# A change to a kernel

A Trainium2 kernel in raw Bass. Each change is traced through the code before it is run; then its result is given, and at the end why.

## The inputs

From the reference program:

~~~python
kernel_name = 'mk_flamingo_gated_d1_seqx_r2_bcf1f4'
~~~

The reference program's inputs, by name, type and shape:

~~~text
x: float32 [2, 1024, 2048]
ctx_4096: float32 [2, 2048, 2048]
g_xattn: float32 [1]
g_ffn: float32 [1]
L0_xattn_x1_scale: float32 [1]
L0_xattn_x1_zp: float32 [1]
L0_xattn_x2_scale: float32 [1]
L0_xattn_x2_zp: float32 [1]
L0_ffn_base_W: float32 [2048, 2048]
L0_ffn_router_W: float32 [8, 2048]
L0_ffn_lora_A: float32 [8, 2048, 16]
L0_ffn_lora_B: float32 [8, 16, 2048]
~~~

## The kernel

This version passes the check below. Parts that the changes do not touch are left out, as marked.

~~~python
import concourse.bass as bass
from concourse import mybir
from contextlib import ExitStack
F32 = mybir.dt.float32
F32R = mybir.dt.float32r
BF16 = mybir.dt.bfloat16
F16 = mybir.dt.float16
U8 = mybir.dt.uint8
ALU = mybir.AluOpType
ACT = mybir.ActivationFunctionType
AX = mybir.AxisListType
P = 128
D = 2048
TOK = 2048
K = D // P
NW = 512
NB = D // NW
GT = 512
G = TOK // GT
M = GT // P
TILES = G * M
ITS = G * NB
E, R = 8, 16
ER = E * R
AR = ER + E
TOP_K = 2
SCALING = 2.0
EPS = 1e-5
MID = 128.0
PK = 4
CP = K // PK
CTX_STEP = {0: 1, 1: 2, 2: 3, 5: 4, 6: 5, 7: 6, 8: 7}
WK = 2
WP = K // WK
WG = NB * WP
RING = 4
LEAD = 2 * RING
CHAIN_B = 50
KIB = 1024
class Chain:
    def __init__(self, eng, sem, base=0):
        self.eng, self.sem, self.base, self.n = eng, sem, base, 0
    def __call__(self, ins):
        self.n += 1
        ins.then_inc(self.sem, 1)
        self.eng.wait_ge(self.sem, self.base + self.n)
def build(nc, x, ctx, wt, ar, lb, scal, x1s, out):
    es = ExitStack()
    with es:
        top = nc.sbuf_base
        def at(name, off, shape, dt):
            return nc.alloc_sbuf_tensor_at(name, shape, dt, offset=off)
        def psum(name, shape, dt):
            return es.enter_context(nc.psum_tensor(name, shape, dt))
        def sem(name):
            return es.enter_context(nc.semaphore(name))
# ... lines 57 to 60 left out
        CTX = AT1 + 16 * KIB
        CST = CTX + 64 * KIB
        SMALL = CST + 20 * KIB
        LAST = SMALL + 21 * KIB
        xg = [at("x_group_even", XG0, [P, M, D], F32), at("x_group_odd", XG1, [P, M, D], F32)]
        aT = [at("aT_even", AT0, [P, K, GT], BF16), at("aT_odd", AT1, [P, K, GT], BF16)]
        ctxq = at("ctx_quant", CTX, [P, NB, K, NW], BF16)
        cst = [at(f"ctx_stage{s}", CST + 8 * KIB * s, [P, PK, NW], F32) for s in range(2)]
        cu8 = [at(f"ctx_u8_{s}", CST + 16 * KIB + 2 * KIB * s, [P, PK, NW], U8) for s in range(2)]
        anat = at("a_rows", SMALL, [P, D], BF16)
        xu8 = at("x_u8", SMALL + 4 * KIB, [P, D], U8)
        csum = at("ctx_part_sums", SMALL + 6 * KIB, [P, NB, NW], F16)
        half = at("ctx_half_sums", SMALL + 10 * KIB, [P, 2, NW], F16)
        quart = at("ctx_quarter_sums", SMALL + 12 * KIB, [P, NW], F16)
        colb = [at(f"col_term{s}", SMALL + 13 * KIB + 2 * KIB * s, [P, NW], F32) for s in range(2)]
        yev = [at(f"y_evac{s}", SMALL + 17 * KIB + 2 * KIB * s, [P, NW], F32) for s in range(2)]
# ... lines 77 to 79 left out
        hh = at("hT_hi", CTX, [P, K, GT], F32R)
        hl = at("hT_lo", CTX + 32 * KIB, [P, K, GT], F32R)
        arh = at("ar_hi", CST, [P, K, AR], F32R)
        arl = at("ar_lo", CST + 9 * KIB, [P, K, AR], F32R)
        bh = at("b_hi", AT1, [P, D], F32R)
        bl = at("b_lo", AT1 + 8 * KIB, [P, D], F32R)
        res = [at(f"residual{m}", SMALL + 2 * KIB * m, [P, NW], F32) for m in range(M)]
        mids = at("mid_scaled", SMALL + 8 * KIB, [P, M, E, R], F32)
        mth = at("midT_hi", SMALL + 10 * KIB, [P, GT], F32R)
        mtl = at("midT_lo", SMALL + 12 * KIB, [P, GT], F32R)
        mid = at("mid", SMALL + 14 * KIB, [P, M, AR], F32)
# ... lines 91 to 93 left out
        def keep(name, shape, dt, size):
            off, o[0] = o[0], o[0] + (size + 31) // 32 * 32
            return at(name, off, shape, dt)
        idf = keep("identity_f32", [P, P], F32, 512)
        idb = keep("identity_bf16", [P, P], BF16, 256)
        ones = keep("ones_f16", [P, P], F16, 256)
# ... lines 100 to 105 left out
        mv = keep("mean_var", [P, M, 2], F32, 32)
# ... lines 107 to 110 left out
        qs = keep("quant_scale_bias", [P, 4], F32, 16)
        asum = keep("a_row_sum", [P, 1], F32, 4)
        crow = keep("row_terms", [P, TILES], F32, 64)
# ... lines 114 to 120 left out
        s1, z1, s2, z2 = (sc[:, i:i + 1] for i in range(4))
        inv1, inv2, cg, d1, d2, cd1, cd2, ckd = (cst_[:, i:i + 1] for i in range(8))
        gate2 = th[:, 1:2]
        acc = [psum(f"acc{m}", [P, NW], F32) for m in range(M)]
        tpa = psum("aT_psum", [P, K, P], BF16)
        tpb = [tpa[:, 8 * s:8 * s + 8, :].rearrange("p a b -> p (a b)").bitcast(F32) for s in range(2)]
        colp = psum("col_psum", [P, NW], F32)
        s_const = sem("s_const")
# ... lines 129 to 135 left out
        qs_ready = sem("qs_ready")
        xu8_ready = sem("xu8_ready")
# ... lines 138 to 140 left out
        c_in = [sem(f"c_in{s}") for s in range(2)]
        cu8_ready = sem("cu8_ready")
        c_conv = sem("c_conv")
        block_ready = sem("block_ready")
        col_ready = sem("col_ready")
        colb_ready = sem("colb_ready")
        pool_add = sem("pool_add")
        pe_unit = sem("pe_unit")
        evac_done = sem("evac_done")
        x1_ready = sem("x1_ready")
        x1_stored = [sem(f"x1_stored{a}") for a in range(2)]
        s_chain_b = sem("s_chain_b")
# ... lines 153 to 164 left out
        ar_evac = sem("ar_evac")
# ... lines 166 to 173 left out
        out_ready = sem("out_ready")
        out_stored = [sem(f"out_stored{m}") for m in range(M)]
        def rows(t, g, m, n):
            return t[bass.ds(g * GT + m * P, P), n * NW:(n + 1) * NW]
        def w_piece(X):
            Y = X % WG
            k0, n = WK * (Y % WP), Y // WP
            return wt[k0 * P:(k0 + WK) * P, n * NW:(n + 1) * NW].rearrange("(k p) n -> p k n", p=P)
        def lead_piece(i):
            return 4 * AR if i < RING else NW
        block = es.enter_context(nc.Block())
        @block.sync
        def _(sp):
            def load_x(t):
                g, m = t // M, t % M
                if g >= 2:
                    sp.wait_ge(x1_stored[g % 2], 16 * NB * (g // 2))
                sp.dma_start(xg[g % 2][:, m, :], x[t * P:(t + 1) * P, :]).then_inc(x_in[g % 2][m], 16)
            def load_ctx(q):
                c, p = q // CP, q % CP
                b, n = c // NB, c % NB
                if q >= 2:
                    sp.wait_ge(cu8_ready, q - 1)
                src = ctx[b, p * PK * P:(p + 1) * PK * P, n * NW:(n + 1) * NW]
                sp.dma_start(cst[q % 2][:, :, :], src.rearrange("(k p) n -> p k n", p=P))\
                    .then_inc(c_in[q % 2], 16)
            def load_group(g):
                for m in range(M):
                    sp.dma_start(xg[0][:, m, :], x1s[bass.ds(g * GT + m * P, P), :])\
                        .then_inc(g_in[m], 16)
            def load_lead(i, slot):
                w = lead_piece(i)
                if i < RING:
                    src = ar[4 * i * P:4 * (i + 1) * P, :].rearrange("(k p) n -> p k n", p=P)
                    dst = wst[slot][:, 0:w].rearrange("p (k n) -> p k n", n=AR)
                else:
                    src, dst = lb[:, (i - RING) * NW:(i - RING + 1) * NW], wst[slot][:, 0:w]
                sp.dma_start(dst, src).then_inc(w_in[slot], 16)
            def load_w(X):
                sp.dma_start(wst[X % RING][:, :].rearrange("p (k n) -> p k n", n=NW), w_piece(X))\
                    .then_inc(w_in[X % RING], 16)
            def load_res(g, n):
                for m in range(M):
                    sp.dma_start(res[m][:, :], rows(x1s, g, m, n)).then_inc(r_in[m], 16)
            sp.dma_start(sc[:, :], scal).then_inc(s_const, 16)
            load_x(0)
            for p in range(CP):
                load_ctx(p)
                if p + 1 < M:
                    load_x(p + 1)
            load_x(M)
            for i in range(ITS):
                c = CTX_STEP.get(i)
                if c is not None:
                    for p in range(CP):
                        load_ctx(CP * c + p)
                if M + 1 + i < TILES:
                    load_x(M + 1 + i)
                if i == ITS - NB:
                    sp.wait_ge(x1_stored[0], 16 * NB * 2)
                    load_group(0)
                    sp.wait_ge(pe_unit, M * NB * (G - 1))
                    for r in range(RING):
                        load_lead(r, r)
# ... lines 238 to 246 left out
            def group(g, last):
                for j in range(NB):
                    for q in range(WP):
                        X = WP * j + RING + q
# ... lines 251 to 269 left out
        def _(pool):
# ... lines 271 to 273 left out
            pool.memset(tri[:, :, :], 1.0).then_inc(s_id, 1)
            pool.wait_ge(s_id, 4)
            for t in (idf, idb):
                pool.affine_select(out=t[:, :], in_=t[:, :], compare_op=ALU.not_equal, fill=1.0, base=0,
# ... lines 278 to 280 left out
            for i in range(ITS):
                g, n = i // NB, i % NB
                pool.wait_ge(colb_ready, i + 1)
                for m in range(M):
                    pool.wait_ge(xu8_ready, M * g + m + 1)
                    blk = xg[g % 2][:, m, n * NW:(n + 1) * NW]
                    pool.tensor_tensor(blk, blk, colb[i % 2][:, :], ALU.add).then_inc(pool_add, 1)
        @block.scalar
        def _(act):
            act.wait_ge(s_const, 16)
            act.activation(th[:, :], sc[:, 4:6], ACT.Tanh).then_inc(s_gate, 1)
            def std(t):
                act.wait_ge(var_ready, t + 1)
                act.activation(sd[:, 0:1], ve[:, 0:1], ACT.Sqrt).then_inc(std_ready, 1)
            def x_to_u8(t):
                act.wait_ge(qs_ready, t + 1)
                if t >= 1:
                    act.wait_ge(a_ready, t)
                act.activation(xu8[:, :], xg[(t // M) % 2][:, t % M, :], ACT.Identity,
                               scale=qs[:, 0:1], bias=qs[:, 1:2]).then_inc(xu8_ready, 1)
            def ctx_to_u8(q):
                act.wait_ge(c_in[q % 2], 16 * (q // 2 + 1))
                if q >= 2:
                    act.wait_ge(c_conv, q - 1)
                act.activation(cu8[q % 2][:, :, :], cst[q % 2][:, :, :], ACT.Identity,
                               scale=inv2, bias=z2).then_inc(cu8_ready, 1)
            def aT_copy(t):
                g, m = t // M, t % M
                act.wait_ge(tp_ready, t + 1)
                if g >= 2:
                    act.wait_ge(pe_unit, M * NB * (g - 1))
                act.activation(aT[g % 2][:, :, m * P:(m + 1) * P], tpa[:, :, :], ACT.Copy)\
                    .then_inc(aT_ready, 1)
            def evac(u):
                i, m = u // M, u % M
                t = M * (i // NB) + m
                act.wait_ge(pe_unit, u + 1)
                act.wait_ge(a_ready, t + 1)
                if u >= 2:
                    act.wait_ge(x1_ready, u - 1)
                act.activation(yev[u % 2][:, :], acc[m][:, :], ACT.Identity, scale=cg,
                               bias=crow[:, t:t + 1]).then_inc(evac_done, 1)
            def store_x1(i):
                g, n = i // NB, i % NB
                act.wait_ge(x1_ready, M * (i + 1))
                dst = x1s[g * GT:(g + 1) * GT, n * NW:(n + 1) * NW].rearrange("(m p) n -> p m n", p=P)
                act.dma_start(dst, xg[g % 2][:, :, n * NW:(n + 1) * NW]).then_inc(x1_stored[g % 2], 16)
            act.wait_ge(s_cst, 1)
            for t in range(M):
                std(t)
                x_to_u8(t)
                ctx_to_u8(t)
                aT_copy(t)
            for i in range(ITS):
                t, c = M + i, CTX_STEP.get(i)
                if i >= 1:
                    store_x1(i - 1)
                for m in range(M):
                    if c is not None:
                        ctx_to_u8(CP * c + m)
# ... lines 341 to 344 left out
                    evac(M * i + m)
                if t < TILES:
                    aT_copy(t)
                if i == ITS - NB:
                    act.wait_ge(var2_ready, 1)
                    act.activation(sd[:, :], ve[:, :], ACT.Sqrt).then_inc(std2_ready, 1)
                    for r in range(RING):
                        act.wait_ge(w_in[r], 16)
                        w = lead_piece(r)
                        act.activation(arh[:, 4 * r:4 * r + 4, :],
# ... lines 355 to 357 left out
            def w_hi(g, X, lead=LEAD):
                s = X % RING
                act.wait_ge(w_in[s], g * (16 * WG // RING) + 16 * ((lead + X) // RING + 1))
                if lead == LEAD:
                    act.wait_ge(w_used, g * WG + (X - RING + 1))
                act.activation(wh[s][:, :], wst[s][:, :], ACT.Copy).then_inc(wh_ready, 1)
            def b_hi(r):
                act.wait_ge(w_in[r], 16 * 3)
                act.activation(bh[:, r * NW:(r + 1) * NW], wst[r][:, 0:NW], ACT.Copy).then_inc(wh_ready, 1)
            def h_hi(g, k):
                act.wait_ge(t_ready, g * K + (k + 1))
                act.activation(hh[:, k, :], tpb[k % 2], ACT.Copy).then_inc(hh_ready, 1)
# ... lines 370 to 379 left out
            def group(g, last):
                act.wait_ge(lg_ready, g + 1)
                act.activation(ex[:, :, :], lg[:, :, :], ACT.Exp).then_inc(ex_ready, 1)
                for j in range(NB):
                    for q in range(WP):
# ... lines 385 to 393 left out
                        X = WP * j + RING + q
# ... lines 395 to 403 left out
        def _(dve):
# ... lines 405 to 413 left out
            link(dve.tensor_scalar(cd2, cg, d2, None, ALU.mult))
            dve.tensor_scalar(ckd, cd1, d2, float(D), ALU.mult, ALU.mult).then_inc(s_cst, 1)
            dve.wait_ge(s_cst, 1)
            def chunk_stats(chain, chunks, src):
                for c in range(D // NW):
                    chain(dve.bn_stats(chunks[:, 6 * c:6 * c + 6], src[:, c * NW:(c + 1) * NW]))
            def rstd(chain, w):
                chain(dve.reciprocal(rs[:, 0:w], sd[:, 0:w]))
                chain(dve.tensor_tensor(nt[:, 0:w], rs[:, 0:w], rs[:, 0:w], ALU.mult))
                chain(dve.tensor_tensor(nt[:, 0:w], nt[:, 0:w], ve[:, 0:w], ALU.mult))
                chain(dve.tensor_scalar(nt[:, 0:w], nt[:, 0:w], -0.5, 1.5, ALU.mult, ALU.add))
                chain(dve.tensor_tensor(rs[:, 0:w], rs[:, 0:w], nt[:, 0:w], ALU.mult))
            def x_stats(t):
                g, m = t // M, t % M
                dve.wait_ge(x_in[g % 2][m], 16 * (g // 2 + 1))
                chunk_stats(link, st[:, :], xg[g % 2][:, m, :])
                link(dve.bn_aggr(mv[:, 0, :], st[:, :]))
                dve.tensor_scalar(ve[:, 0:1], mv[:, 0, 1:2], EPS, None, ALU.add).then_inc(var_ready, 1)
            def x_scale(t):
                dve.wait_ge(std_ready, t + 1)
                rstd(link, 1)
                link(dve.tensor_scalar(qs[:, 0:1], rs[:, 0:1], inv1, None, ALU.mult))
                link(dve.tensor_scalar(qs[:, 2:3], mv[:, 0, 0:1], qs[:, 0:1], -1.0, ALU.mult, ALU.mult))
                dve.tensor_scalar(qs[:, 1:2], qs[:, 2:3], z1, None, ALU.add).then_inc(qs_ready, 1)
            def x_widen(t):
                dve.wait_ge(xu8_ready, t + 1)
                if t >= 1:
                    dve.wait_ge(tp_ready, t)
                link(dve.tensor_scalar(anat[:, :], xu8[:, :], -MID, 0.0, ALU.add, ALU.add,
                                       accum_out=asum[:, :]))
                dve.tensor_scalar(crow[:, t:t + 1], asum[:, :], cd2, ckd, ALU.mult, ALU.add)\
                    .then_inc(a_ready, 1)
            def ctx_widen(q):
                c, p = q // CP, q % CP
                n = c % NB
                dve.wait_ge(cu8_ready, q + 1)
                if c >= NB:
                    dve.wait_ge(pe_unit, M * (c + 1))
                dst = ctxq[:, n, PK * p:PK * (p + 1), :]
                dve.tensor_scalar(dst, cu8[q % 2][:, :, :], -MID, None, ALU.add).then_inc(c_conv, 1)
                dve.wait_ge(c_conv, q + 1)
                link(dve.tensor_tensor(half[:, :, :], dst[:, 0:2, :], dst[:, 2:4, :], ALU.add))
                to = csum[:, n, :] if p == 0 else quart[:, :]
                link(dve.tensor_tensor(to, half[:, 0, :], half[:, 1, :], ALU.add))
                if p:
                    ins = dve.tensor_tensor(csum[:, n, :], csum[:, n, :], quart[:, :], ALU.add)
                    if p == CP - 1:
                        ins.then_inc(block_ready, 1)
                    else:
                        link(ins)
            def col_term(i):
                dve.wait_ge(col_ready, i + 1)
                if i >= 2:
                    dve.wait_ge(pool_add, M * (i - 1))
                dve.tensor_scalar(colb[i % 2][:, :], colp[:, :], cd1, None, ALU.mult)\
                    .then_inc(colb_ready, 1)
            def x1_add(u):
                i, m = u // M, u % M
                g, n = i // NB, i % NB
                dve.wait_ge(evac_done, u + 1)
                dve.wait_ge(pool_add, u + 1)
                blk = xg[g % 2][:, m, n * NW:(n + 1) * NW]
                dve.tensor_tensor(blk, yev[u % 2][:, :], blk, ALU.add).then_inc(x1_ready, 1)
            for t in range(M):
# ... lines 478 to 480 left out
                ctx_widen(t)
            cb = Chain(dve, s_chain_b)
            def group_stats(chain, g, m):
                dve.wait_ge(g_in[m], g * 16 + 16)
                chunk_stats(chain, st2[:, m, :], xg[0][:, m, :])
            def group_mean_var(chain, m):
                chain(dve.bn_aggr(mv[:, m, :], st2[:, m, :]))
            def group_var(chain):
                dve.tensor_scalar(ve[:, :], mv[:, :, 1], EPS, None, ALU.add).then_inc(var2_ready, 1)
            def normalise(chain, m):
                blk = xg[0][:, m, :]
                ins = dve.tensor_scalar(blk, blk, mv[:, m, 0:1], rs[:, m:m + 1], ALU.subtract, ALU.mult)
                if m == M - 1:
                    ins.then_inc(xn_ready, 1)
                else:
                    chain(ins)
            for i in range(ITS):
                t, c = M + i, CTX_STEP.get(i)
                col_term(i)
                for m in range(M):
                    if c is not None:
                        ctx_widen(CP * c + m)
                    if m == 1 and t < TILES:
                        x_scale(t)
                    x1_add(M * i + m)
# ... lines 506 to 509 left out
                    if i == ITS - NB:
# ... lines 511 to 514 left out
                if i == ITS - NB + 1:
# ... lines 516 to 519 left out
                    for r in range(RING):
                        dve.wait_ge(wh_ready, r + 1)
                        w = lead_piece(r)
                        dve.tensor_tensor(arl[:, 4 * r:4 * r + 4, :],
                                          wst[r][:, 0:w].rearrange("p (k n) -> p k n", n=AR),
                                          arh[:, 4 * r:4 * r + 4, :].bitcast(F32), ALU.subtract)\
                            .then_inc(wl_ready, 1)
            def w_lo(g, X, lead=LEAD):
                s = X % RING
                dve.wait_ge(wh_ready, g * WG + (lead + X + 1))
                dve.tensor_tensor(wl[s][:, :], wst[s][:, :], wh[s][:, :].bitcast(F32), ALU.subtract)\
                    .then_inc(wl_ready, 1)
            def b_lo(r):
                dve.wait_ge(wh_ready, LEAD + r + 1)
                cols = slice(r * NW, (r + 1) * NW)
                dve.tensor_tensor(bl[:, cols], wst[r][:, 0:NW], bh[:, cols].bitcast(F32), ALU.subtract)\
                    .then_inc(wl_ready, 1)
            def h_lo(g, k):
                dve.wait_ge(hh_ready, g * K + (k + 1))
                dve.tensor_tensor(hl[:, k, :], tpb[k % 2], hh[:, k, :].bitcast(F32), ALU.subtract)\
                    .then_inc(hl_ready, 1)
# ... lines 541 to 548 left out
            def router(chain, g):
                for m in range(M):
                    dve.wait_ge(ar_done, g * M + (m + 1))
                    dve.tensor_copy(mid[:, m, :], acc[m][:, 0:AR]).then_inc(ar_evac, 1)
                dve.wait_ge(ar_evac, g * M + M)
                L = mid[:, :, ER:AR]
                chain(dve.tensor_reduce(mx[:, :], L, AX.X, ALU.max))
                dve.tensor_tensor(lg[:, :, :], L, mx[:, :].unsqueeze(2).to_broadcast([P, M, E]),
                                  ALU.subtract).then_inc(lg_ready, 1)
                for m in range(M):
                    lj = mid[:, m, ER:AR].unsqueeze(1).to_broadcast([P, E, E])
                    le = mid[:, m, ER:AR].unsqueeze(2).to_broadcast([P, E, E])
                    chain(dve.tensor_tensor(rank[:, m, :, :], lj, le, ALU.is_gt))
                    chain(dve.tensor_tensor(rankeq[:, m, :, :], lj, le, ALU.is_equal))
                    chain(dve.tensor_tensor(rankeq[:, m, :, :], rankeq[:, m, :, :], tri[:, :, :], ALU.mult))
                chain(dve.tensor_tensor(rank[:, :, :, :], rank[:, :, :, :], rankeq[:, :, :, :], ALU.add))
                chain(dve.tensor_reduce(rk[:, :, :], rank[:, :, :, :], AX.X, ALU.add))
                dve.wait_ge(ex_ready, g + 1)
                chain(dve.scalar_tensor_tensor(out=wsel[:, :, :], in0=rk[:, :, :], scalar=float(TOP_K),
                                               in1=ex[:, :, :], op0=ALU.is_lt, op1=ALU.mult))
                chain(dve.tensor_reduce(den[:, :], wsel[:, :, :], AX.X, ALU.add))
                chain(dve.reciprocal(den[:, :], den[:, :]))
                chain(dve.scalar_tensor_tensor(out=wsel[:, :, :], in0=wsel[:, :, :], scalar=SCALING,
                                               in1=den[:, :].unsqueeze(2).to_broadcast([P, M, E]),
                                               op0=ALU.mult, op1=ALU.mult))
                for m in range(M):
                    ins = dve.tensor_tensor(mids[:, m, :, :],
                                            mid[:, m, 0:ER].rearrange("p (e r) -> p e r", r=R),
                                            wsel[:, m, :].unsqueeze(2).to_broadcast([P, E, R]), ALU.mult)
                    if m == M - 1:
                        ins.then_inc(mids_ready, 1)
                    else:
                        chain(ins)
            def group(g, last):
                chain = Chain(dve, s_chain_b, g * CHAIN_B)
                router(chain, g)
                for j in range(NB):
                    for q in range(WP):
# ... lines 587 to 601 left out
                        X = WP * j + RING + q
# ... lines 603 to 608 left out
                    for m in range(M):
                        dve.wait_ge(acc_done, g * ITS + (M * j + m + 1))
                        dve.wait_ge(r_in[m], g * (16 * NB) + 16 * (j + 1))
                        dve.scalar_tensor_tensor(out=res[m][:, :], in0=acc[m][:, :], scalar=gate2,
                                                 in1=res[m][:, :], op0=ALU.mult, op1=ALU.add)\
                            .then_inc(out_ready, 1)
                assert last or chain.n == CHAIN_B, chain.n
            with dve.Fori(0, G - 1) as g:
# ... lines 617 to 619 left out
        def _(pe):
            pe.wait_ge(s_id, 7)
            def transpose_a(t):
                pe.wait_ge(a_ready, t + 1)
                if t >= 1:
                    pe.wait_ge(aT_ready, t)
                for k in range(K):
                    ins = pe.transpose(tpa[:, k, :], anat[:, k * P:(k + 1) * P], idb[:, :])
                ins.then_inc(tp_ready, 1)
            for t in range(M):
                transpose_a(t)
            for i in range(ITS):
                g, n = i // NB, i % NB
                pe.wait_ge(block_ready, NB * (g // 2) + n + 1)
                if i >= 1:
                    pe.wait_ge(colb_ready, i)
                pe.matmul(colp[:, :], ones[:, :], csum[:, n, :], start=True, stop=True).then_inc(col_ready, 1)
                for m in range(M):
                    u = M * i + m
                    pe.wait_ge(aT_ready, M * g + m + 1)
                    if i >= 1:
                        pe.wait_ge(evac_done, u - M + 1)
                    for k in range(K):
                        ins = pe.matmul(acc[m][:, :], aT[g % 2][:, k, m * P:(m + 1) * P], ctxq[:, n, k, :],
                                        start=(k == 0), stop=(k == K - 1))
                    ins.then_inc(pe_unit, 1)
                if M + i < TILES:
                    transpose_a(M + i)
            def three(out_, lh, ll, rh, rl, first, final):
                pe.matmul(out_, lh, rh, start=first, stop=False)
                pe.matmul(out_, lh, rl, start=False, stop=False)
                return pe.matmul(out_, ll, rh, start=False, stop=final)
            def transpose_h(g, k):
                if k == 0:
                    pe.wait_ge(xn_ready, g + 1)
                if not (isinstance(g, int) and k < 2):
                    pe.wait_ge(hl_ready, g * K + (k - 1))
                for m in range(M):
                    ins = pe.transpose(tpb[k % 2][:, m * P:(m + 1) * P], xg[0][:, m, k * P:(k + 1) * P],
                                       idf[:, :])
                ins.then_inc(t_ready, 1)
            def tok(m):
                return slice(m * P, (m + 1) * P)
            def ar_slice(g, k):
                if k == 0:
                    pe.wait_ge(wl_ready, RING)
                pe.wait_ge(hl_ready, g * K + (k + 1))
                for m in range(M):
                    if k == 0:
                        if isinstance(g, int):
                            pe.wait_ge(evac_done, M * (ITS - 1) + m + 1)
                        else:
                            pe.wait_ge(out_ready, g * ITS + (m + 1 - M))
                    ins = three(acc[m][:, 0:AR], hh[:, k, tok(m)], hl[:, k, tok(m)],
                                arh[:, k, :], arl[:, k, :], k == 0, k == K - 1)
                    if k == K - 1:
                        ins.then_inc(ar_done, 1)
            transpose_h(0, 0)
            transpose_h(0, 1)
# ... lines 679 to 682 left out
            def group(g, last):
                for j in range(NB):
                    for q in range(WP):
                        X = WP * j + q
                        s = X % RING
                        pe.wait_ge(wl_ready, g * WG + (LEAD + X + 1))
                        for kk in range(WK):
                            k = WK * q + kk
                            cols = slice(kk * NW, (kk + 1) * NW)
                            for m in range(M):
                                if k == 0 and j == 0:
                                    pe.wait_ge(ar_evac, g * M + (m + 1))
                                elif k == 0:
                                    pe.wait_ge(out_ready, g * ITS + (M * (j - 1) + m + 1))
                                ins = three(acc[m][:, :], hh[:, k, tok(m)], hl[:, k, tok(m)],
                                            wh[s][:, cols], wl[s][:, cols], k == 0, False)
                            if kk == WK - 1:
                                ins.then_inc(w_used, 1)
                            if j == NB - 1 and not last:
                                transpose_h(g + 1, k)
                        if j == 0 and q == 3:
                            pe.wait_ge(mids_ready, g + 1)
                            for m in range(M):
                                ins = pe.transpose(colp[:, tok(m)],
                                                   mids[:, m, :, :].rearrange("p e r -> p (e r)"), idf[:, :])
                            ins.then_inc(mt_ready, 1)
                    cols = slice(j * NW, (j + 1) * NW)
                    if j == 0:
                        pe.wait_ge(mtl_ready, g + 1)
                    for m in range(M):
                        three(acc[m][:, :], mth[:, tok(m)], mtl[:, tok(m)], bh[:, cols], bl[:, cols],
                              False, True).then_inc(acc_done, 1)
                if not last:
                    for k in range(K):
# ... lines 717 to 720 left out
def kernel(x, ctx_4096, g_xattn, g_ffn, L0_xattn_x1_scale, L0_xattn_x1_zp, L0_xattn_x2_scale,
# ... lines 722 to 736 left out
    nc = bacc.Bacc("TRN2", target_bir_lowering=False, num_devices=1)
    args = [nc.dram_tensor(n, a.shape, F32, kind="ExternalInput").ap() for n, a in arrays.items()]
    args.append(nc.dram_tensor("x1_scratch", (TOK, D), F32, kind="Internal").ap())
    args.append(nc.dram_tensor("out_0", (TOK, D), F32, kind="ExternalOutput").ap())
# ... lines 741 to 744 left out
~~~

## The check

Each version is built for the chip and then run in the instruction-level simulator with its race detector on. The run must end, and the outputs must be finite and agree with the reference within bounds. A version can fail by a data race, a semaphore race, a deadlock, NaN or inf, wrong values, a read of memory that it has not written, or a refusal by the build. The simulator fills memory that was never written with NaN and refuses most reads of bytes that still belong to an earlier tile. The race detector takes semaphore waits and drains, with what follows from them, as order. Queue order serves between TensorE's matmuls and transposes, except in the row-tile case below; on another engine it does not order a compute instruction's write after an earlier compute instruction's read, whatever the distance. It also counts as data races, when nothing orders them, two engines on one PSUM bank and 32-partition quadrant, reads included; two matmuls from different row tiles of one tiling mode into one bank and quadrant; and two Pool instructions in which different Q7 cores both read or both write the same 16 partitions, the cores being counted from each operand's start partition. A wait on an engine's compute instruction covers its earlier compute instructions. Most reads of SBUF or PSUM bytes last written under another tensor's name are refused, padding included.

## Change 1, to the kernel above

~~~diff
--- before.py
+++ after.py
@@ -29,21 +29,28 @@
 MID = 128.0
 PK = 4
 CP = K // PK
-CTX_STEP = {0: 1, 1: 2, 2: 3, 5: 4, 6: 5, 7: 6, 8: 7}
+CS = 3
 WK = 2
 WP = K // WK
 WG = NB * WP
 RING = 4
 LEAD = 2 * RING
-CHAIN_B = 50
+CHAIN_B = 54
 KIB = 1024
+PIECES_IN = {0: 4, 1: 4, 2: 4, 5: 3, 6: 3, 7: 3, 8: 3, 9: 2, 10: 2}
+PIECES = {i: [CP + sum(PIECES_IN.get(h, 0) for h in range(i)) + e for e in range(PIECES_IN.get(i, 0))]
+          for i in range(ITS)}
 class Chain:
     def __init__(self, eng, sem, base=0):
         self.eng, self.sem, self.base, self.n = eng, sem, base, 0
-    def __call__(self, ins):
+    def signal(self, ins):
         self.n += 1
         ins.then_inc(self.sem, 1)
+    def wait(self):
         self.eng.wait_ge(self.sem, self.base + self.n)
+    def __call__(self, ins):
+        self.signal(ins)
+        self.wait()
 def build(nc, x, ctx, wt, ar, lb, scal, x1s, out):
     es = ExitStack()
     with es:
@@ -60,27 +67,24 @@
         AT1 = AT0 + 16 * KIB
         CTX = AT1 + 16 * KIB
         CST = CTX + 64 * KIB
-        SMALL = CST + 20 * KIB
-        LAST = SMALL + 21 * KIB
+        SMALL = CST + 28 * KIB
+        LAST = SMALL + 22 * KIB
         xg = [at("x_group_even", XG0, [P, M, D], F32), at("x_group_odd", XG1, [P, M, D], F32)]
         aT = [at("aT_even", AT0, [P, K, GT], BF16), at("aT_odd", AT1, [P, K, GT], BF16)]
         ctxq = at("ctx_quant", CTX, [P, NB, K, NW], BF16)
-        cst = [at(f"ctx_stage{s}", CST + 8 * KIB * s, [P, PK, NW], F32) for s in range(2)]
-        cu8 = [at(f"ctx_u8_{s}", CST + 16 * KIB + 2 * KIB * s, [P, PK, NW], U8) for s in range(2)]
+        cst = [at(f"ctx_stage{s}", CST + 8 * KIB * s, [P, PK, NW], F32) for s in range(CS)]
+        cu8 = [at(f"ctx_u8_{s}", CST + 24 * KIB + 2 * KIB * s, [P, PK, NW], U8) for s in range(2)]
         anat = at("a_rows", SMALL, [P, D], BF16)
         xu8 = at("x_u8", SMALL + 4 * KIB, [P, D], U8)
         csum = at("ctx_part_sums", SMALL + 6 * KIB, [P, NB, NW], F16)
-        half = at("ctx_half_sums", SMALL + 10 * KIB, [P, 2, NW], F16)
-        quart = at("ctx_quarter_sums", SMALL + 12 * KIB, [P, NW], F16)
-        colb = [at(f"col_term{s}", SMALL + 13 * KIB + 2 * KIB * s, [P, NW], F32) for s in range(2)]
-        yev = [at(f"y_evac{s}", SMALL + 17 * KIB + 2 * KIB * s, [P, NW], F32) for s in range(2)]
+        tree = at("ctx_tree_sums", SMALL + 10 * KIB, [P, K // 2, NW], F16)
+        colb = [at(f"col_term{s}", SMALL + 18 * KIB + 2 * KIB * s, [P, NW], F32) for s in range(2)]
         wst = [at(f"w_stage{s}", AT0 + 4 * KIB * s, [P, WK * NW], F32) for s in range(RING)]
         wh = [at(f"w_hi{s}", XG1 + 8 * KIB * s, [P, WK * NW], F32R) for s in range(RING)]
         wl = [at(f"w_lo{s}", XG1 + 8 * KIB * s + 4 * KIB, [P, WK * NW], F32R) for s in range(RING)]
         hh = at("hT_hi", CTX, [P, K, GT], F32R)
         hl = at("hT_lo", CTX + 32 * KIB, [P, K, GT], F32R)
-        arh = at("ar_hi", CST, [P, K, AR], F32R)
-        arl = at("ar_lo", CST + 9 * KIB, [P, K, AR], F32R)
+        arw = at("ar_hi_lo", CST, [P, K, 2, AR], F32R)
         bh = at("b_hi", AT1, [P, D], F32R)
         bl = at("b_lo", AT1 + 8 * KIB, [P, D], F32R)
         res = [at(f"residual{m}", SMALL + 2 * KIB * m, [P, NW], F32) for m in range(M)]
@@ -125,6 +129,9 @@
         tpa = psum("aT_psum", [P, K, P], BF16)
         tpb = [tpa[:, 8 * s:8 * s + 8, :].rearrange("p a b -> p (a b)").bitcast(F32) for s in range(2)]
         colp = psum("col_psum", [P, NW], F32)
+        acc0b = psum("acc0_odd", [P, NW], F32)
+        def bank(j, m):
+            return acc0b if m == 0 and j % 2 else acc[m]
         s_const = sem("s_const")
         s_gate = sem("s_gate")
         s_cst = sem("s_cst")
@@ -138,7 +145,8 @@
         a_ready = sem("a_ready")
         tp_ready = sem("tp_ready")
         aT_ready = sem("aT_ready")
-        c_in = [sem(f"c_in{s}") for s in range(2)]
+        xr_ready = sem("xr_ready")
+        c_in = [sem(f"c_in{s}") for s in range(CS)]
         cu8_ready = sem("cu8_ready")
         c_conv = sem("c_conv")
         block_ready = sem("block_ready")
@@ -146,7 +154,6 @@
         colb_ready = sem("colb_ready")
         pool_add = sem("pool_add")
         pe_unit = sem("pe_unit")
-        evac_done = sem("evac_done")
         x1_ready = sem("x1_ready")
         x1_stored = [sem(f"x1_stored{a}") for a in range(2)]
         s_chain_b = sem("s_chain_b")
@@ -192,11 +199,11 @@
             def load_ctx(q):
                 c, p = q // CP, q % CP
                 b, n = c // NB, c % NB
-                if q >= 2:
-                    sp.wait_ge(cu8_ready, q - 1)
+                if q >= CS:
+                    sp.wait_ge(cu8_ready, q - CS + 1)
                 src = ctx[b, p * PK * P:(p + 1) * PK * P, n * NW:(n + 1) * NW]
-                sp.dma_start(cst[q % 2][:, :, :], src.rearrange("(k p) n -> p k n", p=P))\
-                    .then_inc(c_in[q % 2], 16)
+                sp.dma_start(cst[q % CS][:, :, :], src.rearrange("(k p) n -> p k n", p=P))\
+                    .then_inc(c_in[q % CS], 16)
             def load_group(g):
                 for m in range(M):
                     sp.dma_start(xg[0][:, m, :], x1s[bass.ds(g * GT + m * P, P), :])\
@@ -217,18 +224,19 @@
                     sp.dma_start(res[m][:, :], rows(x1s, g, m, n)).then_inc(r_in[m], 16)
             sp.dma_start(sc[:, :], scal).then_inc(s_const, 16)
             load_x(0)
-            for p in range(CP):
+            load_ctx(0)
+            load_x(1)
+            for p in range(1, CP):
                 load_ctx(p)
-                if p + 1 < M:
-                    load_x(p + 1)
-            load_x(M)
+            load_x(2)
+            load_x(3)
             for i in range(ITS):
-                c = CTX_STEP.get(i)
-                if c is not None:
-                    for p in range(CP):
-                        load_ctx(CP * c + p)
-                if M + 1 + i < TILES:
-                    load_x(M + 1 + i)
+                for q in PIECES[i][:1]:
+                    load_ctx(q)
+                if M + i < TILES:
+                    load_x(M + i)
+                for q in PIECES[i][1:]:
+                    load_ctx(q)
                 if i == ITS - NB:
                     sp.wait_ge(x1_stored[0], 16 * NB * 2)
                     load_group(0)
@@ -278,11 +286,22 @@
                                    pattern=[[-1, P]], channel_multiplier=1).then_inc(s_id, 1)
             pool.affine_select(out=tri[:, :, :], in_=tri[:, :, :], compare_op=ALU.is_gt, fill=0.0, base=0,
                                pattern=[[1, E], [-1, E]], channel_multiplier=0).then_inc(s_id, 1)
+            def ctx_widen(q):
+                c, p = q // CP, q % CP
+                pool.wait_ge(cu8_ready, q + 1)
+                if c >= NB:
+                    pool.wait_ge(pe_unit, M * (c + 1))
+                pool.tensor_scalar(ctxq[:, c % NB, PK * p:PK * (p + 1), :], cu8[q % 2][:, :, :], -MID, 1.0,
+                                   ALU.add, ALU.mult).then_inc(c_conv, 1)
+            for q in range(CP):
+                ctx_widen(q)
             for i in range(ITS):
                 g, n = i // NB, i % NB
-                pool.wait_ge(colb_ready, i + 1)
-                for m in range(M):
-                    pool.wait_ge(xu8_ready, M * g + m + 1)
+                for m in range(M):
+                    for q in PIECES[i][m:m + 1]:
+                        ctx_widen(q)
+                    pool.wait_ge(colb_ready, i + 1)
+                    pool.wait_ge(xr_ready, M * g + m + 1)
                     blk = xg[g % 2][:, m, n * NW:(n + 1) * NW]
                     pool.tensor_tensor(blk, blk, colb[i % 2][:, :], ALU.add).then_inc(pool_add, 1)
         @block.scalar
@@ -299,10 +318,10 @@
                 act.activation(xu8[:, :], xg[(t // M) % 2][:, t % M, :], ACT.Identity,
                                scale=qs[:, 0:1], bias=qs[:, 1:2]).then_inc(xu8_ready, 1)
             def ctx_to_u8(q):
-                act.wait_ge(c_in[q % 2], 16 * (q // 2 + 1))
+                act.wait_ge(c_in[q % CS], 16 * (q // CS + 1))
                 if q >= 2:
                     act.wait_ge(c_conv, q - 1)
-                act.activation(cu8[q % 2][:, :, :], cst[q % 2][:, :, :], ACT.Identity,
+                act.activation(cu8[q % 2][:, :, :], cst[q % CS][:, :, :], ACT.Identity,
                                scale=inv2, bias=z2).then_inc(cu8_ready, 1)
             def aT_copy(t):
                 g, m = t // M, t % M
@@ -311,15 +330,10 @@
                     act.wait_ge(pe_unit, M * NB * (g - 1))
                 act.activation(aT[g % 2][:, :, m * P:(m + 1) * P], tpa[:, :, :], ACT.Copy)\
                     .then_inc(aT_ready, 1)
-            def evac(u):
-                i, m = u // M, u % M
-                t = M * (i // NB) + m
-                act.wait_ge(pe_unit, u + 1)
+            def row_term(t):
                 act.wait_ge(a_ready, t + 1)
-                if u >= 2:
-                    act.wait_ge(x1_ready, u - 1)
-                act.activation(yev[u % 2][:, :], acc[m][:, :], ACT.Identity, scale=cg,
-                               bias=crow[:, t:t + 1]).then_inc(evac_done, 1)
+                tile = xg[(t // M) % 2][:, t % M, :]
+                act.activation(tile, tile, ACT.Identity, bias=crow[:, t:t + 1]).then_inc(xr_ready, 1)
             def store_x1(i):
                 g, n = i // NB, i % NB
                 act.wait_ge(x1_ready, M * (i + 1))
@@ -329,29 +343,35 @@
             for t in range(M):
                 std(t)
                 x_to_u8(t)
-                ctx_to_u8(t)
+                if t < 2:
+                    ctx_to_u8(t)
                 aT_copy(t)
+                row_term(t)
+                if t == 1:
+                    ctx_to_u8(2)
+                    ctx_to_u8(3)
             for i in range(ITS):
-                t, c = M + i, CTX_STEP.get(i)
+                t = M + i
                 if i >= 1:
                     store_x1(i - 1)
                 for m in range(M):
-                    if c is not None:
-                        ctx_to_u8(CP * c + m)
+                    for q in PIECES[i][m:m + 1]:
+                        ctx_to_u8(q)
                     if m == 1 and t < TILES:
                         std(t)
                     if m == 2 and t < TILES:
                         x_to_u8(t)
-                    evac(M * i + m)
+                    if m == 2 and 1 <= i and t - 1 < TILES:
+                        aT_copy(t - 1)
                 if t < TILES:
-                    aT_copy(t)
+                    row_term(t)
                 if i == ITS - NB:
                     act.wait_ge(var2_ready, 1)
                     act.activation(sd[:, :], ve[:, :], ACT.Sqrt).then_inc(std2_ready, 1)
                     for r in range(RING):
                         act.wait_ge(w_in[r], 16)
                         w = lead_piece(r)
-                        act.activation(arh[:, 4 * r:4 * r + 4, :],
+                        act.activation(arw[:, 4 * r:4 * r + 4, 0, :],
                                        wst[r][:, 0:w].rearrange("p (k n) -> p k n", n=AR), ACT.Copy)\
                             .then_inc(wh_ready, 1)
             store_x1(ITS - 1)
@@ -416,7 +436,8 @@
             dve.wait_ge(s_cst, 1)
             def chunk_stats(chain, chunks, src):
                 for c in range(D // NW):
-                    chain(dve.bn_stats(chunks[:, 6 * c:6 * c + 6], src[:, c * NW:(c + 1) * NW]))
+                    chain.signal(dve.bn_stats(chunks[:, 6 * c:6 * c + 6], src[:, c * NW:(c + 1) * NW]))
+                chain.wait()
             def rstd(chain, w):
                 chain(dve.reciprocal(rs[:, 0:w], sd[:, 0:w]))
                 chain(dve.tensor_tensor(nt[:, 0:w], rs[:, 0:w], rs[:, 0:w], ALU.mult))
@@ -433,8 +454,8 @@
                 dve.wait_ge(std_ready, t + 1)
                 rstd(link, 1)
                 link(dve.tensor_scalar(qs[:, 0:1], rs[:, 0:1], inv1, None, ALU.mult))
-                link(dve.tensor_scalar(qs[:, 2:3], mv[:, 0, 0:1], qs[:, 0:1], -1.0, ALU.mult, ALU.mult))
-                dve.tensor_scalar(qs[:, 1:2], qs[:, 2:3], z1, None, ALU.add).then_inc(qs_ready, 1)
+                dve.scalar_tensor_tensor(out=qs[:, 1:2], in0=mv[:, 0, 0:1], scalar=qs[:, 0:1], in1=z1,
+                                         op0=ALU.mult, op1=ALU.subtract, reverse1=True).then_inc(qs_ready, 1)
             def x_widen(t):
                 dve.wait_ge(xu8_ready, t + 1)
                 if t >= 1:
@@ -443,43 +464,36 @@
                                        accum_out=asum[:, :]))
                 dve.tensor_scalar(crow[:, t:t + 1], asum[:, :], cd2, ckd, ALU.mult, ALU.add)\
                     .then_inc(a_ready, 1)
-            def ctx_widen(q):
-                c, p = q // CP, q % CP
-                n = c % NB
-                dve.wait_ge(cu8_ready, q + 1)
-                if c >= NB:
-                    dve.wait_ge(pe_unit, M * (c + 1))
-                dst = ctxq[:, n, PK * p:PK * (p + 1), :]
-                dve.tensor_scalar(dst, cu8[q % 2][:, :, :], -MID, None, ALU.add).then_inc(c_conv, 1)
-                dve.wait_ge(c_conv, q + 1)
-                link(dve.tensor_tensor(half[:, :, :], dst[:, 0:2, :], dst[:, 2:4, :], ALU.add))
-                to = csum[:, n, :] if p == 0 else quart[:, :]
-                link(dve.tensor_tensor(to, half[:, 0, :], half[:, 1, :], ALU.add))
-                if p:
-                    ins = dve.tensor_tensor(csum[:, n, :], csum[:, n, :], quart[:, :], ALU.add)
-                    if p == CP - 1:
+            def ctx_sums(c):
+                dve.wait_ge(c_conv, CP * (c + 1))
+                src, w = ctxq[:, c % NB, :, :], K // 2
+                while w:
+                    dst = tree[:, 0:w, :] if w > 1 else csum[:, c % NB, :].unsqueeze(1)
+                    ins = dve.tensor_tensor(dst, src[:, 0:w, :], src[:, w:2 * w, :], ALU.add)
+                    if w > 1:
+                        link(ins)
+                    else:
                         ins.then_inc(block_ready, 1)
-                    else:
-                        link(ins)
+                    src, w = tree, w // 2
             def col_term(i):
                 dve.wait_ge(col_ready, i + 1)
                 if i >= 2:
                     dve.wait_ge(pool_add, M * (i - 1))
                 dve.tensor_scalar(colb[i % 2][:, :], colp[:, :], cd1, None, ALU.mult)\
                     .then_inc(colb_ready, 1)
-            def x1_add(u):
+            def evac(u):
                 i, m = u // M, u % M
                 g, n = i // NB, i % NB
-                dve.wait_ge(evac_done, u + 1)
+                dve.wait_ge(pe_unit, u + 1)
                 dve.wait_ge(pool_add, u + 1)
                 blk = xg[g % 2][:, m, n * NW:(n + 1) * NW]
-                dve.tensor_tensor(blk, yev[u % 2][:, :], blk, ALU.add).then_inc(x1_ready, 1)
+                dve.scalar_tensor_tensor(out=blk, in0=acc[m][:, :], scalar=cg, in1=blk, op0=ALU.mult,
+                                         op1=ALU.add).then_inc(x1_ready, 1)
             for t in range(M):
                 x_stats(t)
                 x_scale(t)
                 x_widen(t)
-                ctx_widen(t)
-            cb = Chain(dve, s_chain_b)
+            ctx_sums(0)
             def group_stats(chain, g, m):
                 dve.wait_ge(g_in[m], g * 16 + 16)
                 chunk_stats(chain, st2[:, m, :], xg[0][:, m, :])
@@ -495,18 +509,19 @@
                 else:
                     chain(ins)
             for i in range(ITS):
-                t, c = M + i, CTX_STEP.get(i)
+                t = M + i
                 col_term(i)
                 for m in range(M):
-                    if c is not None:
-                        ctx_widen(CP * c + m)
                     if m == 1 and t < TILES:
                         x_scale(t)
-                    x1_add(M * i + m)
+                    evac(M * i + m)
                     if m == 0 and t < TILES:
                         x_stats(t)
                     if m == 2 and t < TILES:
                         x_widen(t)
+                    for q in PIECES[i][m:m + 1]:
+                        if q % CP == CP - 1:
+                            ctx_sums(q // CP)
                     if i == ITS - NB:
                         group_stats(link, 0, m)
                         group_mean_var(link, m)
@@ -520,9 +535,9 @@
                     for r in range(RING):
                         dve.wait_ge(wh_ready, r + 1)
                         w = lead_piece(r)
-                        dve.tensor_tensor(arl[:, 4 * r:4 * r + 4, :],
+                        dve.tensor_tensor(arw[:, 4 * r:4 * r + 4, 1, :],
                                           wst[r][:, 0:w].rearrange("p (k n) -> p k n", n=AR),
-                                          arh[:, 4 * r:4 * r + 4, :].bitcast(F32), ALU.subtract)\
+                                          arw[:, 4 * r:4 * r + 4, 0, :].bitcast(F32), ALU.subtract)\
                             .then_inc(wl_ready, 1)
             def w_lo(g, X, lead=LEAD):
                 s = X % RING
@@ -549,7 +564,11 @@
             def router(chain, g):
                 for m in range(M):
                     dve.wait_ge(ar_done, g * M + (m + 1))
-                    dve.tensor_copy(mid[:, m, :], acc[m][:, 0:AR]).then_inc(ar_evac, 1)
+                    chain.signal(dve.tensor_copy(mid[:, m, :], acc[m][:, 0:AR]))
+                chain.wait()
+                for m in range(M):
+                    dve.tensor_tensor(mid[:, m, :], acc[m][:, AR:2 * AR], mid[:, m, :], ALU.add)\
+                        .then_inc(ar_evac, 1)
                 dve.wait_ge(ar_evac, g * M + M)
                 L = mid[:, :, ER:AR]
                 chain(dve.tensor_reduce(mx[:, :], L, AX.X, ALU.max))
@@ -609,7 +628,7 @@
                     for m in range(M):
                         dve.wait_ge(acc_done, g * ITS + (M * j + m + 1))
                         dve.wait_ge(r_in[m], g * (16 * NB) + 16 * (j + 1))
-                        dve.scalar_tensor_tensor(out=res[m][:, :], in0=acc[m][:, :], scalar=gate2,
+                        dve.scalar_tensor_tensor(out=res[m][:, :], in0=bank(j, m)[:, :], scalar=gate2,
                                                  in1=res[m][:, :], op0=ALU.mult, op1=ALU.add)\
                             .then_inc(out_ready, 1)
                 assert last or chain.n == CHAIN_B, chain.n
@@ -626,25 +645,31 @@
                 for k in range(K):
                     ins = pe.transpose(tpa[:, k, :], anat[:, k * P:(k + 1) * P], idb[:, :])
                 ins.then_inc(tp_ready, 1)
-            for t in range(M):
-                transpose_a(t)
+            transpose_a(0)
+            transpose_a(1)
             for i in range(ITS):
                 g, n = i // NB, i % NB
-                pe.wait_ge(block_ready, NB * (g // 2) + n + 1)
-                if i >= 1:
-                    pe.wait_ge(colb_ready, i)
-                pe.matmul(colp[:, :], ones[:, :], csum[:, n, :], start=True, stop=True).then_inc(col_ready, 1)
+                c = NB * (g // 2) + n
+                pe.wait_ge(c_conv, CP * (c + 1))
                 for m in range(M):
                     u = M * i + m
                     pe.wait_ge(aT_ready, M * g + m + 1)
                     if i >= 1:
-                        pe.wait_ge(evac_done, u - M + 1)
+                        pe.wait_ge(x1_ready, u - M + 1)
                     for k in range(K):
                         ins = pe.matmul(acc[m][:, :], aT[g % 2][:, k, m * P:(m + 1) * P], ctxq[:, n, k, :],
                                         start=(k == 0), stop=(k == K - 1))
                     ins.then_inc(pe_unit, 1)
-                if M + i < TILES:
-                    transpose_a(M + i)
+                    if m == 0:
+                        pe.wait_ge(block_ready, c + 1)
+                        if i >= 1:
+                            pe.wait_ge(colb_ready, i)
+                        pe.matmul(colp[:, :], ones[:, :], csum[:, n, :], start=True, stop=True)\
+                            .then_inc(col_ready, 1)
+                    if i == 0 and m + 2 < M:
+                        transpose_a(m + 2)
+                    if m == 1 and M <= M + i - 1 < TILES:
+                        transpose_a(M + i - 1)
             def three(out_, lh, ll, rh, rl, first, final):
                 pe.matmul(out_, lh, rh, start=first, stop=False)
                 pe.matmul(out_, lh, rl, start=False, stop=False)
@@ -667,11 +692,13 @@
                 for m in range(M):
                     if k == 0:
                         if isinstance(g, int):
-                            pe.wait_ge(evac_done, M * (ITS - 1) + m + 1)
-                        else:
+                            pe.wait_ge(x1_ready, M * (ITS - 1) + m + 1)
+                        elif m > 0:
                             pe.wait_ge(out_ready, g * ITS + (m + 1 - M))
-                    ins = three(acc[m][:, 0:AR], hh[:, k, tok(m)], hl[:, k, tok(m)],
-                                arh[:, k, :], arl[:, k, :], k == 0, k == K - 1)
+                    both = arw[:, k, :, :].rearrange("p s n -> p (s n)")
+                    pe.matmul(acc[m][:, 0:2 * AR], hh[:, k, tok(m)], both, start=(k == 0), stop=False)
+                    ins = pe.matmul(acc[m][:, 0:2 * AR], hl[:, k, tok(m)], both, start=False,
+                                    stop=(k == K - 1))
                     if k == K - 1:
                         ins.then_inc(ar_done, 1)
             transpose_h(0, 0)
@@ -692,9 +719,11 @@
                             for m in range(M):
                                 if k == 0 and j == 0:
                                     pe.wait_ge(ar_evac, g * M + (m + 1))
-                                elif k == 0:
+                                elif k == 0 and m > 0:
                                     pe.wait_ge(out_ready, g * ITS + (M * (j - 1) + m + 1))
-                                ins = three(acc[m][:, :], hh[:, k, tok(m)], hl[:, k, tok(m)],
+                                elif k == 0 and j > 1:
+                                    pe.wait_ge(out_ready, g * ITS + (M * (j - 2) + 1))
+                                ins = three(bank(j, m)[:, :], hh[:, k, tok(m)], hl[:, k, tok(m)],
                                             wh[s][:, cols], wl[s][:, cols], k == 0, False)
                             if kk == WK - 1:
                                 ins.then_inc(w_used, 1)
@@ -710,7 +739,7 @@
                     if j == 0:
                         pe.wait_ge(mtl_ready, g + 1)
                     for m in range(M):
-                        three(acc[m][:, :], mth[:, tok(m)], mtl[:, tok(m)], bh[:, cols], bl[:, cols],
+                        three(bank(j, m)[:, :], mth[:, tok(m)], mtl[:, tok(m)], bh[:, cols], bl[:, cols],
                               False, True).then_inc(acc_done, 1)
                 if not last:
                     for k in range(K):
@@ -734,7 +763,7 @@
         "in_scal": np.broadcast_to(np.concatenate([np.asarray(s).reshape(1) for s in scal])[None, :], (P, 6)),
     }
     arrays = {n: np.ascontiguousarray(a) for n, a in arrays.items()}
-    nc = bacc.Bacc("TRN2", target_bir_lowering=False, num_devices=1)
+    nc = bacc.Bacc("TRN2", target_bir_lowering=False, num_devices=1, dynamic_dma_scratch_size=4096)
     args = [nc.dram_tensor(n, a.shape, F32, kind="ExternalInput").ap() for n, a in arrays.items()]
     args.append(nc.dram_tensor("x1_scratch", (TOK, D), F32, kind="Internal").ap())
     args.append(nc.dram_tensor("out_0", (TOK, D), F32, kind="ExternalOutput").ap())
~~~

### Trace

1. Hunks in order.
- Constants: `CTX_STEP` becomes `PIECES`, `CS = 3`, `CHAIN_B = 54`. `Chain` is split into `signal` and `wait`.
- SBUF map: `cst` has three slots, `tree` replaces `half`/`quart`, `colb` moves, `yev` goes, and `arw` merges `arh`/`arl`.
- PSUM: `acc0b` and `bank(j, m)` are added.
- Semaphores: `xr_ready` and a third `c_in` are added; `evac_done` is removed.
- SP: load order and the `cst` ring.
- Pool: takes over `ctx_widen` and waits on `xr_ready`.
- ACT: `evac` is replaced by an in-place `row_term`; `aT_copy` shifts.
- DVE: batched `bn_stats`, fused `qs`, `ctx_sums`, fused `evac`, two-step router evacuation.
- PE: only two opening transposes; `colp` matmul after unit m=0; further transposes inside the loop; router matmul over 2*AR columns.
- Build: `dynamic_dma_scratch_size=4096`.

2. Piece table. The counts are 4+4+4+3+3+3+3+2+2 = 28, and the CP = 4 opening pieces make 32, which is 8 blocks of 4. i=0 has 4..7, i=2 has 12..15, i=5 has 16,17,18, i=6 has 19,20,21, i=7 has 22,23,24, i=10 has 30,31. Block 4 (16..19) is needed at i=8 and is finished at i=6. Block 7 is needed at i=11 and is finished at i=10. The supply is early enough.

3. Does Pool overwrite `ctxq` too soon? For piece 16, c=4, `pool.wait_ge(pe_unit, M * (c + 1))` is 20, so i=0..4 are done, and i=4 is the last user of n=0 in the first half. Piece 24 has c=6 and waits for 28, i.e. through i=6. The DVE reads in `ctx_sums(0)` are covered too, because PE waits on `block_ready` before the later units. This closes.

4. Space. The fixed part goes from 201 to 210 KiB and the scratch drops by 12 KiB from 16 to 4, so the net need falls by 3 KiB against the passing layout. PSUM: `acc` 4 banks, `tpa` 16*128*2 = 4096 bytes = 2 banks, `colp` 1, `acc0b` 1: 8 banks exactly. `arw` takes 16*2*136*4 = 17408 bytes of the 28 KiB region.

5. `cst` and `cu8` rings. SP waits `cu8_ready, q - CS + 1`: q=3 waits 1, so piece 0 is read. ACT waits `c_in[q % CS]` at 16*(q//3+1): q=3 on slot 0 waits 32. `cu8` reuse waits `c_conv, q - 1`: q=2 waits 1, and Pool has read piece 0. These rings are ordered.

6. In-place `row_term(t)` on ACT. It writes the tile that `x_to_u8(t)` read on ACT, and queue order alone does not cover that. `act.wait_ge(a_ready, t + 1)` is met by DVE after `dve.wait_ge(xu8_ready, t + 1)`, so the earlier read is complete. Pool then waits `xr_ready, M * g + m + 1`. Ordered.

7. `chunk_stats` signals four times and waits once. The four writes go to disjoint six-column pieces of `st`, and the wait comes before `bn_aggr`. Each tile adds the same four increments. The fused `qs[:, 1:2]` computes z1 - mean*qs0 with `reverse1=True`, the same value as before.

8. `ctx_sums(0)`: w=8 adds `ctxq` halves into `tree[:, 0:8]`; w=4 and w=2 fold in place with `link`; w=1 writes `csum` and increments `block_ready`. The sums stay within 2048 in magnitude, which F16 holds exactly. Arithmetic is sound.

9. Opening, PE against DVE. PE issues `transpose_a(0)` and `transpose_a(1)`, which bring `tp_ready` to 2. It enters i=0, c=0, waits `c_conv` 4, then for m=0 waits `aT_ready` 1 and runs the 16 matmuls. Next in program order is
`if m == 0:` / `pe.wait_ge(block_ready, c + 1)`, i.e. `block_ready` at 1. Only after that wait and the `colp` matmul comes `if i == 0 and m + 2 < M:` / `transpose_a(m + 2)`, i.e. `transpose_a(2)`.

10. Who raises `block_ready` to 1? Only `ins.then_inc(block_ready, 1)` in `ctx_sums`. Its first call stands after the loop `for t in range(M):` with `x_stats(t)`, `x_scale(t)`, `x_widen(t)`, so DVE must first pass `x_widen(3)`.

11. Can `x_widen(3)` pass? It contains `if t >= 1:` / `dve.wait_ge(tp_ready, t)`. t=1 needs 1: met by `transpose_a(0)`. t=2 needs 2: met by `transpose_a(1)`. t=3 needs 3, and the third increment belongs to `transpose_a(2)`. PE has not issued it, because it is held on `block_ready` 1. The wait guards `anat`, which `transpose_a(2)` must read before tile 3 overwrites it.

12. Could another path supply the missing value? `tp_ready` is incremented only by `ins.then_inc(tp_ready, 1)` in `transpose_a`; the later loop call `transpose_a(M + i - 1)` needs i >= 1. DVE's queue is strict FIFO per the Trainium skill's PSUM page, and its waits hold what follows, so `ctx_sums(0)` cannot overtake `x_widen(3)`. The old PE code issued all four transposes before its first `block_ready` wait, so this cycle is new.

13. Does the rest of the opening reach that point? ACT's `aT_copy(0)` and `aT_copy(1)` need `tp_ready` 1 and 2, both met. After t=1 ACT converts pieces 2 and 3, waiting `c_conv` 1 and 2; Pool takes pieces 0..3 from its opening loop, so `c_conv` reaches 4. SP's `load_ctx(3)` needs `cu8_ready` 1, met, then tiles 2 and 3 load. DVE completes `x_widen(2)`, and `x_scale(3)` waits for `std(3)`. ACT at t=2 first waits `tp_ready` 3 in `aT_copy(2)`, so ACT is stuck there as well and DVE in fact stops at `std_ready, 4`. This refines step 11: DVE stops slightly earlier, in the same cycle, since `aT_copy(2)` also needs `transpose_a(2)`.

14. Remaining places. The router reads both halves `acc[m][:, 0:AR]` and `[AR:2 * AR]`, 1088 bytes, inside a bank. CHAIN_B grows by 4 for the M signals in the router while `chunk_stats` keeps its count, which agrees with 54. Skipped waits for m=0 use `acc0b` at odd j: the last odd j=3 leaves `acc[0]` free, and its j=2 read precedes the DVE work that feeds the next group.

15. Weighing. PE waits for `block_ready` 1, which DVE gives after tile 3; tile 3 needs ACT past `aT_copy(2)`, which needs `transpose_a(2)`, which PE issues after that wait. The cycle is met on every schedule before any output is written, and no earlier race or refusal was found in the printed lines. The forecast is a hang in the opening.

Verdict before the run: it deadlocks (chance of passing: 2 in 100).

### Result

The version deadlocked.

~~~text
DeadlockException: Deadlock detected!
simulate(): machine quiescent with 18 timeline(s) still parked — deadlock:
  core 0 I-136: parked on SemWait { wait: SyncWait { sync_type: semaphore, id: 124, ant_name: Some("cu8_ready"), wait_mode: sem_ge_imm, wait_value: Some(5), wait_reg: None }, receive_overhead_ns: 0 }
  core 0 I-1859: parked on SemWait { wait: SyncWait { sync_type: semaphore, id: 114, ant_name: Some("std_ready"), wait_mode: sem_ge_imm, wait_value: Some(4), wait_reg: None }, receive_overhead_ns: 7 }
  core 0 I-3349: parked on SemWait { wait: SyncWait { sync_type: semaphore, id: 126, ant_name: Some("block_ready"), wait_mode: sem_ge_imm, wait_value: Some(1), wait_reg: None }, receive_overhead_ns: 29 }
[cut]
~~~

## Trying a fix

Steps 9 to 13 found it: PE holds at `block_ready` 1 before `transpose_a(2)`, so ACT cannot pass `aT_copy(2)` and DVE parks at `std_ready` 4 in `x_scale(3)`. `cu8_ready` 5 is downstream, awaited by `load_ctx(7)` and `ctx_widen(4)`. `transpose_a(2)` must precede that wait.

~~~diff
--- before.py
+++ after.py
@@ -661,4 +661,6 @@
                                         start=(k == 0), stop=(k == K - 1))
                     ins.then_inc(pe_unit, 1)
+                    if i == 0 and m + 2 < M:
+                        transpose_a(m + 2)
                     if m == 0:
                         pe.wait_ge(block_ready, c + 1)
@@ -667,6 +669,4 @@
                         pe.matmul(colp[:, :], ones[:, :], csum[:, n, :], start=True, stop=True)\
                             .then_inc(col_ready, 1)
-                    if i == 0 and m + 2 < M:
-                        transpose_a(m + 2)
                     if m == 1 and M <= M + i - 1 < TILES:
                         transpose_a(M + i - 1)
~~~

`transpose_a(2)` needs `a_ready` 3 and `aT_ready` 2, neither of which rests on `block_ready`. Its `tp_ready` 3 frees `aT_copy(2)`, then `x_widen(3)` and `ctx_sums(0)`. `transpose_a(3)` follows unit 1 and serves unit 3. Counts and memory stay the same. The risk is a second fault in the later loop or the router, hidden by the opening hang; the printed waits there close, while left-out lines remain unchecked. Chance of passing: 82 in 100.

The patched version passed the check.

The run confirms that moving the `transpose_a(m + 2)` call ahead of `block_ready` cures the circular wait in the simulator; the patched version was not run on a chip. The cause's "must precede that wait" is too strong: calling `ctx_sums(0)` before `x_scale(3)` would also serve. The patch keeps the whole change; it only puts `transpose_a(2)` before the opening `colp` matmul, and `transpose_a(3)` stays between units 1 and 2.

## Why change 1 failed

The deciding rule comes from the code: every engine waits in program order, and no other increment exists for the counts in the cycle. In the kernel before the change, PE issued all four transposes before its first `block_ready` wait, so that wait held back nothing that its producer needed. A chip would hang too, since the debugging page of the Trainium skill counts unsatisfiable semaphore waits as a cause of hangs.

The trace in hindsight. Steps 9 to 13 decided the case, and step 13 rightly moved the DVE stop from `tp_ready` 3 in `x_widen(3)` to `std_ready` 4. Recounted: 28 + 4 = 32 pieces, 17408 and 1088 bytes, eight banks, 50 + 4 = 54. Step 14's claim that the `j=2` read precedes the work feeding the next group rested partly on left-out DVE lines. The patched version keeps all lines outside the moved call, so its pass supports the closings on rings, space and chain count in the simulator.

To carry over. When instructions are moved behind a semaphore wait on their engine, follow that semaphore's producer back through its engine's program order and check that nothing ahead of it needs one of the moved instructions, directly or through another engine.
